# A change to a kernel

A Trainium2 kernel in Tile for eight cores. Each change is traced through the code before it is run; then its result is given, and at the end why.

## The inputs

From the reference program:

~~~python
kernel_name = 'mk_xattn_ffn_d1_seqx_r2_c568e7'
~~~

The reference program's inputs, by name, type and shape, before any split over the cores:

~~~text
x: bfloat16 [8, 512, 512]
ctx_1024: bfloat16 [8, 512, 512]
L0_xattn_Wq: bfloat16 [512, 512]
L0_xattn_bq: bfloat16 [512]
L0_xattn_Wk: bfloat16 [512, 512]
L0_xattn_bk: bfloat16 [512]
L0_xattn_Wv: bfloat16 [512, 512]
L0_xattn_bv: bfloat16 [512]
L0_xattn_Wo: bfloat16 [512, 512]
L0_xattn_bo: bfloat16 [512]
L0_ffn_w_gate: bfloat16 [1536, 512]
L0_ffn_w_up: bfloat16 [1536, 512]
L0_ffn_w_down: bfloat16 [512, 1536]
~~~

## The kernel

This version passes the check below. Parts that the changes do not touch are left out, as marked.

~~~python
import numpy as np
import concourse.bass as bass
from concourse import mybir, bass_isa
from concourse.libnrt import PhysicalAddress, get_dma_mask_from_physical, logical_to_physical_core_id
F32 = mybir.dt.float32
BF = mybir.dt.bfloat16
# ... lines 7 to 12 stand in the diff
ALL = [list(range(8))]
ROWS = ("core_a", "core_b", "hbm")
S, E, NH, D = 512, 512, 16, 32
def input_shard_spec():
    return {
        "x": (ROWS, None, None),
        "ctx_1024": (ROWS, None, None),
        "L0_ffn_w_gate": (ROWS, None),
# ... lines 21 to 23 left out
def _tables():
# ... lines 25 to 27 left out
    emb = np.concatenate([f, f], axis=-1)
    cos = np.tile(np.cos(emb).T, (4, 1))
    sin = np.tile(np.sin(emb).T, (4, 1))
    ident = np.eye(128)
# ... lines 32 to 38 left out
    for e in range(128):
        sel[e, 0, e // 32] = sel[e, 1, 4 + e // 32] = 1.0
    pairs = np.zeros((128, 32))
    for h in range(8):
        pairs[h, h % 4 // 2] = 1.0
    return np.concatenate([ident, rot, sel.reshape(128, 16), pairs, cos, sin], axis=1).astype(ml_dtypes.bfloat16)
class Plan:
    def __init__(self):
# ... lines 47 to 55 stand in the diff
            seen.add(name)
            fn(e)
        assert len(seen) == len(self.tasks)
ORDER = """
n1:V n0:V n3:V bp:T g0:V g3:V g1:V n2:V sd0:A ri0:V g2:V xn0:V sd1:A xn1:V fx0:T et:A
ri1:V bpe:V fx1:T fe0:V Pk0:T fe1:V xn2:V xn3:V fx2:T Qk0:A fx3:T fe2:V fe3:V Sk0:V Pq0:T T1k0:V
T2k0:V Rk0:T Qq0:A Ak0:V T2q0:V Sq0:V Rq0:T T1q0:V N0:T Aq0:V Pq1:T NT0:V MB201:T NU0:V Qq1:A MA00:T
H0:T V3:T da0:V T2q1:G HE0:V Sq1:V XB201:A da1:V V0:T VE3:V XA00:A LB201:G da2:V MB200:T VE0:A Rq1:T
da3:V LA00:G MB101:T XB200:A ea1:V Pk1:T ds:V T1q1:G XB101:A ea0:V MB100:T dq1:G Aq1:V Fo1:T Qk1:A Fo3:T
MA01:T es:V dq3:G Eo1:A V2:T Eo3:V XA01:A T2k1:V dq0:G T1k1:V Rk1:T XB100:A Sk1:V dq2:G Fo0:T Ak1:V
N1:T VE2:A LA01:G dc:V MA10:T MB110:T Eo0:A NT1:V dm2:G Pk2:T NU1:V dm3:G H1:T Pq2:T Qk2:A HE1:V
dm0:G XA10:A T1k2:V Fo2:T dm1:G T2k2:V V1:T XB110:A Eo2:V Sk2:V eq0:G w10:T Qq2:A VE1:V LB200:G w11:T
w1e0:A MB111:T T1q2:V eq1:G Sq2:V Rk2:T w1e1:A MA11:T T2q2:V N2:T LA10:G Ak2:V XB111:A Rq2:T ec:V Pk3:T
NT2:V em2b:G XA11:A em1b:G Aq2:V em0b:G em3a:G AM00:T Qk3:A NU2:V MB210:T em3b:G DN00:V MA21:T em0a:G DR00:V
XB210:A H2:T AD00:V Pq3:T LA11:G HE2:V T1k3:V XA21:A Sk3:V em2a:G AM10:T T2k3:V em1a:G MB121:T Qq3:A DN10:V
LA21:G DR10:V w2:T XB121:A AD10:V MB120:T T1q3:G w2e:V AT00:T Rk3:T Sq3:V XB120:A AT10:T AE00:V MA20:T slab:G
AE10:V N3:T LB210:G Ak3:V XA20:A MB211:T NT3:V AM01:T XB211:A LA20:G T2q3:V MB220:T DN01:V NU3:V Rq3:T DR01:V
XB220:A LB211:G H3:T MB221:T AD01:V HE3:V Aq3:V AT01:T XB221:A AM20:T LB220:G AE01:V MA30:T DN20:V AM11:T DR20:V
LB221:G XA30:A AD20:V AT20:T DN11:V MA31:T DR11:V LA30:G AE20:V MB130:T XA31:A AD11:V O1s:T AT11:T XB130:A LA31:G
MB230:T AE11:V O10:T O11:T XB230:A O12:T AM30:T MB131:T DN30:V LB230:G DR30:V MB231:T XB131:A AD30:V AM21:T AT30:T
XB231:A O0s:T DN21:V AE30:V DR21:V O00:T AD21:V O01:T LB231:G root:A O13:T AT21:T O02:T B1:V O03:T AM31:T
# ... lines 77 to 82 stand in the diff
    V, A, G, T = nc.vector, nc.scalar, nc.gpsimd, nc.tensor
    out = outs[0]
    pid = nc.partition_id()
    table = nc.inline_tensor(_tables(), "xattn_tables")
    with tc.sbuf_pool(name="keep", bufs=1) as keep:
        consts = keep.tile([128, 1328], BF, name="consts")
        ident = consts[:, 0:128]
        rot = consts[:, 128:256]
# ... lines 91 to 94 left out
        ones = keep.tile([128, 128], BF, name="ones")
        x1 = keep.tile([128, 4, 512], F32, name="x1")
        xn2T = [keep.tile([128, 512], BF, name=f"xqT{h}") for h in range(4)]
        wall = keep.tile([128, 8, 2304], BF, name="wall")
        w1all, w2all = wall[:, :, 0:1536], wall[:, :, 1536:2304]
        w1b = keep.tile([128, 4, 8, 128], BF, name="w1b")
        xn2 = keep.tile([128, 4, 512], BF, name="xn2")
        mx1 = keep.tile([128, 4], F32, name="mx1")
        def exchange(src, k, name):
            loc = keep.tile([128, 1], F32, name=f"loc_{name}")
            V.tensor_reduce(out=loc[:], in_=src, axis=AX.X, op=OP.max)
            got = keep.tile([128, 8], F32, name=f"got_{name}")
# ... lines 107 to 110 left out
            one = keep.tile([128, 1], F32, name=f"one_{name}")
            V.tensor_reduce(out=one[:], in_=got[:], axis=AX.X, op=OP.max)
            top = keep.tile([128, 1], F32, name=f"top_{name}")
            G.partition_all_reduce(top[:], one[:], 128, bass_isa.ReduceOp.max)
            return top
        def send_max(src, name):
            loc = keep.tile([128, 1], F32, name=f"loc_{name}")
            if src is not None:
                V.tensor_reduce(out=loc[:], in_=src, axis=AX.X, op=OP.max)
            got = keep.tile([128, 8], F32, name=f"got_{name}")
            return loc, got
        def send(loc, got, name):
            with tc.collective(replica_groups=ALL, shared_outs=[got[:]], sems=1, stream=name) as cc:
                (recv,) = cc.sems
                inc = cc.remote_dma_broadcast_einops(got[:], loc[:], remote_sem=recv, repeat="R p f -> S p (R f)")
                cc.wait_inc(recv, inc, acquire=[got[:]], expected_ns=1200)
        def receive(got, name):
            one = keep.tile([128, 1], F32, name=f"one_{name}")
            V.tensor_reduce(out=one[:], in_=got[:], axis=AX.X, op=OP.max)
            top = keep.tile([128, 1], F32, name=f"top_{name}")
            G.partition_all_reduce(top[:], one[:], 128, bass_isa.ReduceOp.max)
            return top
        def qscale(top, factor, name):
            sc = keep.tile([128, 1], F32, name=f"sc_{name}")
            if factor is None:
                V.tensor_scalar(out=sc[:], in0=top[:], scalar1=1.0 / 32767.0, scalar2=1e-12, op0=OP.mult, op1=OP.max)
            else:
                V.tensor_scalar(out=sc[:], in0=top[:], scalar1=factor[:, 0:1], scalar2=1.0 / 32767.0, op0=OP.mult, op1=OP.mult)
                V.tensor_scalar(out=sc[:], in0=sc[:], scalar1=1e-12, scalar2=None, op0=OP.max)
            inv = keep.tile([128, 1], F32, name=f"inv_{name}")
            V.reciprocal(out=inv[:], in_=sc[:])
            if factor is not None:
                V.tensor_scalar(out=inv[:], in0=inv[:], scalar1=factor[:, 0:1], scalar2=None, op0=OP.mult)
            return sc, inv
        with tc.sbuf_pool(name="att", bufs=1) as sb, tc.sbuf_pool(name="pw", bufs=3) as pw, tc.psum_pool(name="ps", bufs=2) as ps, tc.manual_schedule(engines={mybir.EngineType.PE, mybir.EngineType.DVE, mybir.EngineType.Activation, mybir.EngineType.Pool}):
# ... lines 146 to 151 left out
            G.memset(bo[:], 0.0)
# ... lines 153 to 161 left out
            for i, n in enumerate(("q", "k", "v")):
# ... lines 163 to 180 left out
            eps = keep.tile([128, 1], F32, name="eps")
            V.memset(eps[:], 1e-5)
            dummy = keep.tile([128, 1], F32, name="dummy")
            A.activation(dummy[:], eps[:], AF.Sqrt)
            bias = sb.tile([128, 3, 4], F32, name="bias")
            wm = ps.tile([128, 2, 512], F32, name="wm", tag="s")
# ... lines 187 to 189 left out
            def evac(eng, out, in_):
                if eng is A:
                    A.copy(out, in_)
# ... lines 193 to 196 left out
            def flip(src, b, name, tag="o"):
                tp = ps.tile([128, 4, 128], BF, name=f"tp_{name}{b}", tag=tag)
                for h in range(4):
                    T.transpose(tp[:, h, :], src[:, b, h * 128:(h + 1) * 128], ident)
                return tp
# ... lines 202 to 204 left out
            def project_v_mm(t):
                pv = ps.tile([128, 512], F32, name=f"pv{t}", tag="w")
# ... lines 207 to 209 left out
            def project_v_evac(t, eng):
                evac(eng, vv[:, t, :, 0:32], pvs[t][:].rearrange("p (h d) -> p h d", d=32))
# ... lines 212 to 215 left out
            def proj_mm(n, et):
                src, bi = srcs[n]
# ... lines 218 to 238 left out
            neg = sb.tile([8, 128], BF, name="neg")
            V.memset(neg[:], -1.04 * 0.5 / np.sqrt(D))
            sqs, bounds = {}, {}
            def square(n, et, eng):
                sq = pw.tile([128, 512], BF, name=f"sq{n}{et}", tag=f"sq{n}", bufs=1)
# ... lines 244 to 251 left out
            def norms_top(et):
                top = sb.tile([8, 1], F32, name=f"top{et}")
# ... lines 254 to 315 left out
            def attend_den(et, half):
                po = pos[et, half]
                dn = den[:, 2 * et + half].rearrange("p (a b) c -> p a b c", a=2)
# ... lines 319 to 335 left out
            def attend_bias(et, half, eng):
                dst, src = attT[:, et, 256 * half:256 * half + 256], pts[et, half][:].rearrange("p a b -> p (a b)")
# ... lines 338 to 400 left out
                be = sb.tile([128, 1], F32, name="be")
# ... lines 402 to 451 left out
            class Dequant:
                def __init__(self, raw, nb, name):
                    self.w, self.nb, self.name = raw.rearrange("p (b c) -> p b c", c=32), nb, name
                    self.am, self.sc, self.iv = (sb.tile([128, nb, 1], F32, name=f"{t}{name}") for t in ("am", "wsc", "wiv"))
                    self.qi = sb.tile([128, nb, 32], I16, name=f"wq{name}")
                    self.qf = sb.tile([128, nb, 32], BF, name=f"wf{name}")
                    self.dq = sb.tile([128, nb, 32], BF, name=f"dq{name}")
                    self.flat = self.dq[:].rearrange("p b c -> p (b c)")
                def amax(self, b0):
                    V.tensor_reduce(out=self.am[:, b0:b0 + 12].rearrange("p b c -> p (b c)"), in_=self.w[:, b0:b0 + 12], axis=AX.X, op=OP.max, apply_absolute_value=True)
                def scale(self):
                    V.tensor_scalar(out=self.sc[:], in0=self.am[:], scalar1=1.0 / 7.0, scalar2=1e-12, op0=OP.mult, op1=OP.max)
                    V.reciprocal(out=self.iv[:], in_=self.sc[:])
# ... lines 465 to 470 left out
            def gather_slab(dst, slab, name):
                with tc.collective(replica_groups=ALL, shared_outs=[dst[:]], sems=1, stream=name) as cc:
                    (recv,) = cc.sems
                    inc = cc.remote_dma_broadcast_einops(dst[:], slab[:], remote_sem=recv, repeat="R p f -> S p R f")
                    cc.wait_inc(recv, inc, acquire=[dst[:]])
            def slab1_T(hp):
                tp = ps.tile([128, 2, 3, 128], BF, name=f"tw{hp}", tag="o")
# ... lines 478 to 482 left out
            def slab2_T():
                tp = ps.tile([128, 12, 64], BF, name="tw2", tag="o")
# ... lines 485 to 490 left out
            sd = sb.tile([128, 4], F32, name="sd")
# ... lines 492 to 506 left out
            def flip_bias():
                bp = ps.tile([128, 12], BF, name="bp", tag="w")
                T.transpose(bp[:], braw[:], ident[0:12, 0:12])
                return bp
            warm_pe(11)
            plan = Plan()
            engs = {"T": T, "A": A, "V": V, "G": G}
            tiles = {}
            def do(fn, *args):
                return lambda e: fn(*args)
            def step(key, fn):
                def run(e):
                    tiles[key] = fn()
                return run
            def move(dst, key, view=None):
                def run(e):
                    src = tiles[key][:]
                    evac(engs[e], dst, src if view is None else src.rearrange(view[0], **view[1]))
                return run
            def add_norm():
                plan.add("bp", "T", step("bp", flip_bias))
                plan.add("bpe", "V", move(bias[:].rearrange("p a b -> p (a b)"), "bp"), deps=["bp"])
                for h in range(2):
# ... lines 530 to 532 left out
                    plan.add(f"sd{h}", "A", do(in_root, h), deps=[f"g{2 * h}", f"g{2 * h + 1}"])
                    plan.add(f"ri{h}", "V", do(in_rstd, h), deps=[f"sd{h}"])
                    for i in (2 * h, 2 * h + 1):
                        plan.add(f"xn{i}", "V", do(in_norm, i), deps=[f"ri{h}"])
                        plan.add(f"fx{i}", "T", step(f"fx{i}", lambda i=i: flip(xn, i, "x")), deps=[f"xn{i}"])
                        plan.add(f"fe{i}", "VA", move(xnT[:, :, 128 * i:128 * i + 128], f"fx{i}"), deps=[f"fx{i}"])
                plan.add("et", "A", do(exp_table), deps=["sd0", "sd1"])
            def add_proj(et):
                for n in ("k", "q"):
                    plan.add(f"P{n}{et}", "T", do(proj_mm, n, et), deps=[f"Rk{et - 1}", f"Rq{et - 1}"] if et else ["fe0", "fe1", "fe2", "fe3"] if n == "q" else [])
                    plan.add(f"Q{n}{et}", "A", do(proj_evac, n, et), deps=[f"P{n}{et}", "bpe"])
                    for w, (wn, tab) in enumerate((("t2", sin), ("t1", cos))):
                        plan.add(f"T{2 - w}{n}{et}", "VG", (lambda n, wn, tab: lambda e: rot_mul(n, et, wn, tab, engs[e]))(n, wn, tab), deps=[f"Q{n}{et}"])
                    plan.add(f"S{n}{et}", "VG", (lambda n: lambda e: square(n, et, engs[e]))(n), deps=[f"Q{n}{et}"] + ([f"N{et - 1}"] if et else []))
# ... lines 547 to 553 left out
            def add_scores(et):
                for piece, tm, ta in (("A", 0.31, 0.79), ("B1", 0.43, 1.0), ("B2", 0.31, 0.79)):
                    for pr in range(2):
                        m = f"M{piece}{et}{pr}"
                        plan.add(m, "T", do(scores_mm, et, piece, pr), deps=[f"Ak{et}", f"Aq{et}"])
                        x_ = f"X{piece}{et}{pr}"
                        plan.add(x_, "A", do(scores_exp, et, piece, pr), deps=[m, f"HE{et}", "et"])
                        if piece != "B1":
                            plan.add(f"L{piece}{et}{pr}", "G", do(causal_mask, et, piece, pr), deps=[x_])
            def add_attend(et, half):
# ... lines 564 to 570 left out
                plan.add(f"AE{k}", "VA", (lambda e: attend_bias(et, half, engs[e])), deps=[f"AT{k}"])
            def add_dequant():
                for c in range(4):
                    plan.add(f"da{c}", "V", do(d1.amax, 12 * c))
                plan.add("ds", "V", do(d1.scale), deps=[f"da{c}" for c in range(4)])
                for c in range(4):
                    plan.add(f"dq{c}", "G", do(d1.quant, 12 * c), deps=["ds"])
                plan.add("dc", "V", do(d1.clamp), deps=[f"dq{c}" for c in range(4)])
                for c in range(4):
                    plan.add(f"dm{c}", "G", do(d1.mul, 12 * c, 12 * c, 12), deps=["dc"])
                for c in range(2):
                    plan.add(f"ea{c}", "V", do(d2.amax, 12 * c))
                plan.add("es", "V", do(d2.scale), deps=["ea0", "ea1"])
                for c in range(2):
                    plan.add(f"eq{c}", "G", do(d2.quant, 12 * c), deps=["es"])
                plan.add("ec", "V", do(d2.clamp), deps=["eq0", "eq1"])
                for r in range(4):
                    plan.add(f"em{r}a", "G", do(d2.mul, 4 * r, 6 * r, 4), deps=["ec"])
                    plan.add(f"em{r}b", "G", do(d2.mul, 16 + 2 * r, 6 * r + 4, 2), deps=["ec"])
                for hp in range(2):
                    plan.add(f"w1{hp}", "T", step(f"w1{hp}", lambda hp=hp: slab1_T(hp)), deps=[f"dm{c}" for c in range(4)])
                    plan.add(f"w1e{hp}", "VA", move(slab1[:, hp * 768:hp * 768 + 768], f"w1{hp}", ("p a b c -> p (a b c)", {})), deps=[f"w1{hp}"])
                plan.add("w2", "T", step("w2", slab2_T), deps=[f"em{r}{c}" for r in range(4) for c in "ab"])
                plan.add("w2e", "VA", move(slab2, "w2", ("p a b -> p (a b)", {})), deps=["w2"])
                plan.add("slab", "G", do(gather_slab, wall, slab, "w"), deps=["w1e0", "w1e1", "w2e"])
            def add_out():
                for b in range(4):
                    plan.add(f"Fo{b}", "T", step(f"Fo{b}", lambda b=b: flip(wo, b, "wo")))
                    plan.add(f"Eo{b}", "AV", move(wT["o"][:, :, 128 * b:128 * b + 128], f"Fo{b}"), deps=[f"Fo{b}"])
                for half in range(2):
                    for sbk in range(2):
                        i = 2 * half + sbk
                        last = [f"A{n}3" for n in "kq"] + [f"VE{t}" for t in range(4)] + [f"AE2{half}"] if half == 0 else ["MB231", f"AE2{half}"]
                        plan.add(f"O{i}s", "T", do(out_acc, half, (), True, False, (sbk,)), deps=last)
# ... lines 605 to 608 left out
                exps = [f"X{p}{et}{pr}" for p in ("A", "B1", "B2") for et in range(4) for pr in range(2)]
                plan.add("root", "A", do(sqrt_table), deps=exps)
                for half in range(2):
# ... lines 612 to 614 left out
                    for i in (a_, b_):
                        plan.add(f"y{i}", "AV", (lambda i: lambda e: out_norm(i, engs[e]))(i), deps=[f"rr{half}"])
                        plan.add(f"z{i}", "V", do(out_max, i), deps=[f"y{i}"])
                        plan.add(f"k{i}", "AV", (lambda i: lambda e: keep_x1(i, engs[e]))(i), deps=[f"y{i}"])
                plan.add("far", "V", do(far_rows), deps=[f"AD{et}{h}" for et in range(4) for h in range(2)])
                plan.add("cnt", "T", step("cnt", count_far), deps=["far", "O33"])
                plan.add("flag", "V", lambda e: V.tensor_copy(out=flag[:], in_=tiles["cnt"][:]), deps=["cnt"])
            def add_v():
                for t in range(4):
                    plan.add(f"V{t}", "T", do(project_v_mm, t))
                    plan.add(f"VE{t}", "VA", (lambda t: lambda e: project_v_evac(t, engs[e]))(t), deps=[f"V{t}"])
# ... lines 626 to 628 left out
            add_proj(0)
            add_scores(0)
            add_v()
            for et in range(1, 4):
                add_proj(et)
                add_scores(et)
            for et in range(4):
                for half in range(2):
# ... lines 637 to 643 stand in the diff
            for par in range(2):
                src = w1all.rearrange("p (k two) (hg c) -> p k two hg c", two=2, c=192)[:, :, par, :, 128:192]
                G.tensor_copy(out=w1b[:, :, :, par * 64:par * 64 + 64], in_=src)
            with tc.If(nc.values_load(flag[0:1, 0:1], min_val=0, max_val=128) > 0):
                attention_with_max()
            top = exchange(mx1[:], 4, "x")
            pT = []
            for h in range(4):
                p = ps.tile([128, 512], BF, name=f"pT{h}", tag="w" if h % 2 else "o")
# ... lines 653 to 658 stand in the diff
                if h % 2 == 0:
                    V.tensor_scalar(out=qi[:], in0=pT[h][:], scalar1=ix[:, 0:1], scalar2=None, op0=OP.mult)
                    V.tensor_copy(out=xn2T[h][:], in_=qi[:])
# ... lines 662 to 679 stand in the diff
                o_ = h * 384 + off
# ... lines 681 to 697 stand in the diff
                        self.last = ap
# ... lines 699 to 910 stand in the diff
                    root = PhysicalAddress.from_phys(logical_to_physical_core_id(arm.logical - rank, arm.node_id_4, trn_type="TRN2"), node_id=arm.node_id_4)
                    if rank == 0:
                        cc.wait_entry_barrier(synchronizes=[t[:] for t in yall])
                        total = sum(bin(get_dma_mask_from_physical(logical_to_physical_core_id(arm.logical + r, arm.node_id_4, trn_type="TRN2"), root.phys)).count("1") for r in range(1, 8))
                        for i in range(4):
                            cc.wait_inc(cc.sems[i], total, acquire=[yall[i][:]], expected_ns=2000)
                    else:
                        mask = get_dma_mask_from_physical(arm.pa.phys, root.phys)
                        for i in range(4):
                            cc.remote_dma(yall[i][:, rank - 1, :], ys[i][:], remote_sem=cc.sems[i], pid=root.pnc, routing_id=root.rid, dma_engine_mask=mask)
            with tc.If(pid == 0):
                for i in range(4):
                    nc.sync.dma_start(out=out[1:8, i * 128:(i + 1) * 128, :].rearrange("r p f -> p r f"), in_=yall[i][:])
~~~

## The check

Each version is built for the chip and then run in the instruction-level simulator with its race detector on. The run must end, and the outputs must be finite and agree with the reference within bounds. A version can fail by a data race, a semaphore race, a deadlock, NaN or inf, wrong values, a read of memory that it has not written, or a refusal by the build. The simulator fills memory that was never written with NaN and refuses most reads of bytes that still belong to an earlier tile. Tile gives a tile its slot at its first write; tiles of one tag take their slots in the order in which the code first writes them, while other ready work may be reordered; a deadlock over slots is found when the kernel is built.

## Change 1, to the kernel above

~~~diff
--- before.py
+++ after.py
@@ -7,6 +7,7 @@
 F16 = mybir.dt.float16
 I16 = mybir.dt.int16
 U16 = mybir.dt.uint16
+I32 = mybir.dt.int32
 AF = mybir.ActivationFunctionType
 OP = mybir.AluOpType
 AX = mybir.AxisListType
@@ -47,9 +48,9 @@
         self.tasks = {}
     def add(self, name, engines, fn, deps=()):
         self.tasks[name] = (engines, fn, deps)
-    def emit(self):
+    def emit(self, order):
         seen = set()
-        for word in ORDER.split():
+        for word in order.split():
             name, e = word.split(":")
             engines, fn, deps = self.tasks[name]
             assert e in engines and name not in seen and all(d in seen for d in deps), word
@@ -77,6 +78,21 @@
 AE21:V B0:V O3s:T DN31:V C1:V C0:V DR31:V O30:T rs0:A AD31:V O31:T O32:T rr0:V AT31:T far:V y1:A
 O2s:T AE31:V O20:T y0:A O33:T z1:V O21:T O22:T k1:A B3:V O23:T k0:A cnt:T B2:V C3:V C2:V
 z0:V rs1:A rr1:V flag:V y2:V y3:A z2:V k3:A k2:A z3:V
+"""
+FFN_ORDER = """
+g0:T sx32k:V g1:T ag0:V cg0:A g2:T ag1:V gp0:V cg1:A g3:T ag2:V gp1:V cg2:A g4:T ag3:V gp2:V
+cg3:A g5:T ag4:V g6:T ag5:V cg4:A gp3:V u0:T cg5:A ag6:V gp4:V cg6:A lg:V gp5:V sdg:G u1:T
+au0:V ong:V gtop:V cu0:A tpg:G u2:T flg:V au1:V ing:V sg:V cu1:A ig:V u3:T sgu:V qg5:V qg0:V
+qg4:A qg2:V qg3:V sgk:V qg1:A tq:V au2:V u4:T ts:A si2:A au3:V cu2:A tu:V u5:T sq2:V tf:V
+au4:V ta:G cu3:A u6:T low:V si1:A au5:V au6:V si5:A sq1:V lu:V neg:V sdu:G si3:A gm1:V sdh:G
+sq5:V onh:V si4:A onu:V gm5:V tph:G tpu:G flh:V gm2:V si0:A inh:V flu:V sq3:V inu:V cu4:A s3u:V
+gm3:V iu:V s3k:V cu5:A sq0:V qu1:V qu2:A gm0:V ih:V sq4:V qu0:A q31:V q30:V q33:A pr1:V pr0:V
+cu6:A ab1:V gm4:V q32:A ab0:V qu3:V q34:A om0:V pr2:V om1:V qu5:A pr3:V hold:V ab2:V ab3:V qu4:A
+om2:V pr4:V q35:A om3:V pr5:V ab4:A om4:V wk0:T ab5:V wk1:T om5:V wk2:T lo:V sdo:G wk3:T wk4:T
+ono:V tpo:G wk5:T flo:V wk6:T ino:V s4:V wk7:T i4:V dq00:V dq01:A dq12:V dc00:V dq02:A dc12:V dm00:T
+dq31:V dc01:A dc02:V dc31:V dq20:V dq22:A dm01:T dq10:V dq32:A dc20:V dc22:V dc10:V dq30:A dc32:V dm02:T dq11:V
+dq21:A dc11:V dc30:A dc21:V dm10:T y0:V dm11:T dm12:T dm20:T y1:V dm21:T dm22:T dm30:T y2:V dm31:T dm32:T
+y3:V
 """
 def kernel(tc, ins, outs):
     nc = tc.nc
@@ -637,7 +653,7 @@
                     add_attend(et, half)
             add_dequant()
             add_out()
-            plan.emit()
+            plan.emit(ORDER)
             warm = keep.tile([128, 1], F32, name="warm")
             G.tensor_copy(out=warm[:], in_=slab[:, 0:1])
             G.partition_all_reduce(warm[:], warm[:], 128, bass_isa.ReduceOp.max)
@@ -653,6 +669,9 @@
                 for i in range(4):
                     T.transpose(p[:, i * 128:(i + 1) * 128], xn2[:, i, h * 128:(h + 1) * 128], ident)
                 pT.append(p)
+            idle = ps.tile([128, 512], F32, name="idle", tag="s")
+            for j in range(4):
+                T.matmul(idle[:], lhsT=xn2[:, 0, 0:128], rhs=xn2[:, 0, :], start=True, stop=True)
             sx, ix = qscale(top, None, "x")
             for h in range(4):
                 qi = sb.tile([128, 512], I16, name=f"xi{h}")
@@ -662,18 +681,28 @@
                 else:
                     A.activation(qi[:], pT[h][:], AF.Copy, scale=ix[:, 0:1])
                     V.tensor_copy(out=xn2T[h][:], in_=qi[:])
-        with tc.sbuf_pool(name="ffn", bufs=1) as sb, tc.sbuf_pool(name="ft", bufs=2) as ft, tc.psum_pool(name="pf", bufs=4) as pf, tc.manual_schedule(engines={mybir.EngineType.DVE, mybir.EngineType.Activation}):
+        with tc.sbuf_pool(name="ffn", bufs=1) as sb, tc.sbuf_pool(name="ft", bufs=3) as ft, tc.psum_pool(name="pf", bufs=4) as pf, tc.manual_schedule(engines={mybir.EngineType.PE, mybir.EngineType.DVE, mybir.EngineType.Activation, mybir.EngineType.Pool}):
             NP = 6
             yall = [sb.tile([128, 7, 512], BF, name=f"yall{i}") for i in range(4)]
             g_raw = sb.tile([128, 12, 512], BF, name="g_raw")
             u_raw = sb.tile([128, 12, 512], BF, name="u_raw")
-            o = sb.tile([128, 12, 512], BF, name="o")
-            mg = sb.tile([128, NP], F32, name="mg")
-            mu = sb.tile([128, NP + 1], F32, name="mu")
-            loc2 = sb.tile([128, 2], F32, name="loc2")
+            o = u_raw
+            ob = sb.tile([128, 4, 12, 128], BF, name="ob")
+            ys = [sb.tile([128, 512], BF, name=f"y{i}") for i in range(4)]
+            mg = sb.tile([128, 7], F32, name="mg")
+            mu = sb.tile([128, 7], F32, name="mu")
             pre = sb.tile([128, 1], F32, name="pre")
             V.memset(pre[:], 0.0)
             A.activation(pre[:], pre[:], AF.Sigmoid)
+            low = sb.tile([128, 1], I32, name="low")
+            tl = {}
+            def column(name, dt=F32):
+                return keep.tile([128, 1], dt, name=name)
+            cols = {n: column(n) for n in ("sx32k", "s32g", "rg", "ig", "sg", "sgu", "sgk", "tf", "gtop", "loc_h", "s32u", "ru", "iu", "s32h", "rh", "ih", "s3u", "s3k", "s32o", "ro", "i4", "s4", "m4", "top_g", "top_u", "top_h", "top_o", "one_g", "one_u", "one_h", "one_o", "loc_g", "loc_u", "loc_o")}
+            tq, ts, tu = column("tq", I16), column("ts", F16), column("tu", U16)
+            gots = {n: keep.tile([128, 8], F32, name=f"got_{n}") for n in "guho"}
+            def c_(n):
+                return cols[n][:, 0:1]
             def dpos(b):
                 return (b % 4) * 2 + b // 4 if b < 8 else (4 + b % 2) * 2 + (b - 8) // 2
             def lhs(off, b, h):
@@ -681,17 +710,29 @@
                 if b < 8:
                     return w1all[:, b, o_:o_ + 128]
                 return w1b[:, b - 8, 2 * h + off // 192, :]
-            def mms(off, pr, name):
-                p = pf.tile([128, 2, 512], F32, name=f"{name}{pr}", tag="p")
-                for c in range(2):
-                    for h in range(4):
-                        T.matmul(p[:, c, :], lhsT=lhs(off, 2 * pr + c, h), rhs=xn2T[h][:], start=(h == 0), stop=(h == 3))
-                return p
             def pair(t, pr):
                 return t[:, 2 * pr:2 * pr + 2, :]
+            def blocks(j):
+                return range(2 * j, 2 * j + 2) if j < 5 else range(j + 5, j + 6)
+            def mms(m, j):
+                bl = blocks(j)
+                p = pf.tile([128, len(bl), 512], F32, name=f"{m}{j}", tag="p")
+                for c, b in enumerate(bl):
+                    for h in range(4):
+                        T.matmul(p[:, c, :], lhsT=lhs(0 if m == "g" else 192, b, h), rhs=xn2T[h][:], start=(h == 0), stop=(h == 3))
+                tl[m, j] = p
+            def amax(m, j):
+                V.tensor_reduce(out=(mg if m == "g" else mu)[:, j:j + 1], in_=tl[m, j][:], axis=AX.XY, op=OP.max, apply_absolute_value=True)
+            def copy(m, j, eng):
+                bl = blocks(j)
+                dst = (g_raw if m == "g" else u_raw)[:, bl[0]:bl[-1] + 1, :]
+                if eng is V:
+                    V.tensor_copy(out=dst, in_=tl[m, j][:])
+                else:
+                    A.copy(dst, tl[m, j][:])
             class Running:
-                def __init__(self, name, op):
-                    self.op, self.last, self.n = op, None, 0
+                def __init__(self, name):
+                    self.last, self.n = None, 0
                     self.bufs = [sb.tile([128, 2, 512], BF, name=f"{name}{i}") for i in range(2)]
                 def add(self, ap):
                     if self.last is None:
@@ -699,212 +740,174 @@
                         return
                     nxt = self.bufs[self.n % 2][:]
                     self.n += 1
-                    V.tensor_tensor(out=nxt, in0=self.last, in1=ap, op=self.op)
+                    V.tensor_tensor(out=nxt, in0=self.last, in1=ap, op=OP.max)
                     self.last = nxt
                 def finish(self, out):
                     t = self.bufs[self.n % 2]
-                    V.tensor_tensor(out=t[:, 0, :], in0=self.last[:, 0, :], in1=self.last[:, 1, :], op=self.op)
-                    V.tensor_tensor(out=t[:, 1, 0:256], in0=t[:, 0, 0:256], in1=t[:, 0, 256:512], op=self.op)
-                    V.tensor_reduce(out=out, in_=t[:, 1, 0:256], axis=AX.X, op=self.op)
-            def scaled(t, name, s32, fac, top):
-                V.tensor_scalar(out=s32[:], in0=top, scalar1=fac, scalar2=32767e-12, op0=OP.mult, op1=OP.max)
-                V.reciprocal(out=t[:], in_=s32[:])
-            def column(name):
-                return keep.tile([128, 1], F32, name=name)
-            gpos = Running("gpos", OP.max)
+                    V.tensor_tensor(out=t[:, 0, :], in0=self.last[:, 0, :], in1=self.last[:, 1, :], op=OP.max)
+                    V.tensor_tensor(out=t[:, 1, 0:256], in0=t[:, 0, 0:256], in1=t[:, 0, 256:512], op=OP.max)
+                    V.tensor_reduce(out=out, in_=t[:, 1, 0:256], axis=AX.X, op=OP.max)
+            gpos, omax = Running("gpos"), Running("omax")
+            def scale(eng, out, in_, s):
+                if eng is A:
+                    A.activation(out, in_, AF.Copy, scale=s)
+                elif eng is G:
+                    G.tensor_scalar(out=out, in0=in_, scalar1=s, scalar2=1.0, op0=OP.mult, op1=OP.mult)
+                else:
+                    V.tensor_scalar(out=out, in0=in_, scalar1=s, scalar2=None, op0=OP.mult)
+            def times(out, in_, s, k=None):
+                if k is None:
+                    V.tensor_scalar(out=c_(out), in0=c_(in_), scalar1=s, scalar2=None, op0=OP.mult)
+                else:
+                    V.tensor_scalar(out=c_(out), in0=c_(in_), scalar1=s, scalar2=k, op0=OP.mult, op1=OP.mult)
+            def floor32(n, fac):
+                V.tensor_scalar(out=c_(f"s32{n}"), in0=c_(f"top_{n}"), scalar1=c_(fac), scalar2=32767e-12, op0=OP.mult, op1=OP.max)
+            def inverse(n):
+                V.reciprocal(out=c_(f"r{n}"), in_=c_(f"s32{n}"))
+            def top(n):
+                G.partition_all_reduce(cols[f"top_{n}"][:], cols[f"one_{n}"][:], 128, bass_isa.ReduceOp.max)
+            def one(n):
+                V.tensor_reduce(out=c_(f"one_{n}"), in_=gots[n][:], axis=AX.X, op=OP.max)
+            def gate_q(pr, eng):
+                tl["qg", pr] = ft.tile([128, 2, 512], I16, name=f"qg{pr}", tag="q", bufs=9)
+                scale(eng, tl["qg", pr][:], pair(g_raw, pr), c_("ig"))
+            def gate_sig(pr):
+                tl["sig", pr] = ft.tile([128, 2, 512], F16, name=f"sig{pr}", tag="sig")
+                A.activation(tl["sig", pr][:], tl["qg", pr][:], AF.Sigmoid, scale=c_("sg"))
+            def gate_sq(pr, eng):
+                tl["sq", pr] = ft.tile([128, 2, 512], U16, name=f"sq{pr}", tag="sq")
+                scale(eng, tl["sq", pr][:], tl["sig", pr][:], 65536.0)
+            def gate_mul(pr):
+                V.tensor_tensor(out=pair(g_raw, pr), in0=tl["qg", pr][:], in1=tl["sq", pr][:], op=OP.mult)
+            def top_q(e):
+                V.tensor_scalar(out=tq[:], in0=c_("gtop"), scalar1=c_("ig"), scalar2=None, op0=OP.mult)
+            def top_sig(e):
+                A.activation(ts[:], tq[:], AF.Sigmoid, scale=c_("sg"))
+            def top_sq(e):
+                V.tensor_scalar(out=tu[:], in0=ts[:], scalar1=65536.0, scalar2=None, op0=OP.mult)
+            def top_mul(e):
+                V.tensor_tensor(out=c_("tf"), in0=tq[:], in1=tu[:], op=OP.mult)
+            def top_all(e):
+                G.partition_all_reduce(cols["loc_h"][:], cols["tf"][:], 128, bass_isa.ReduceOp.max)
+            def top_low(e):
+                V.tensor_scalar(out=low[:], in0=c_("loc_h"), scalar1=c_("sgu"), scalar2=0.28, op0=OP.mult, op1=OP.is_lt)
+            def negative_side(e):
+                with tc.If(nc.values_load(low[0:1, 0:1], min_val=0, max_val=1) > 0):
+                    view = ob[:].rearrange("p i b c -> p i (b c)")
+                    sig, sq, pg = view[:, 0, 0:1024].bitcast(F16), view[:, 1, 0:1024].bitcast(U16), view[:, 2, 0:1024]
+                    for pr in range(NP):
+                        qg = tl["qg", pr][:].rearrange("p a f -> p (a f)")
+                        A.activation(sig, qg, AF.Sigmoid, scale=c_("sg"))
+                        V.tensor_scalar(out=sq, in0=sig, scalar1=65536.0, scalar2=None, op0=OP.mult)
+                        V.tensor_tensor(out=pg, in0=qg, in1=sq, op=OP.mult)
+                        V.tensor_reduce(out=c_("gtop"), in_=pg, axis=AX.X, op=OP.min)
+                        V.scalar_tensor_tensor(out=c_("loc_h"), in0=c_("gtop"), scalar=-1.0, in1=c_("loc_h"), op0=OP.mult, op1=OP.max)
+            def up_q(pr, eng):
+                tl["qu", pr] = ft.tile([128, 2, 512], I16, name=f"qu{pr}", tag="q", bufs=9)
+                scale(eng, tl["qu", pr][:], pair(u_raw, pr), c_("iu"))
+            def gate_q3(pr, eng):
+                tl["q3", pr] = ft.tile([128, 2, 512], I16, name=f"q3{pr}", tag="q3")
+                scale(eng, tl["q3", pr][:], pair(g_raw, pr), c_("ih"))
+            def prod(pr):
+                V.tensor_tensor(out=pair(o, pr), in0=tl["q3", pr][:], in1=tl["qu", pr][:], op=OP.mult)
+            def prod_abs(pr, eng):
+                tl["ab", pr] = ft.tile([128, 2, 512], BF, name=f"ab{pr}", tag="ab", bufs=2)
+                if eng is A:
+                    A.activation(tl["ab", pr][:], pair(o, pr), AF.Abs)
+                else:
+                    V.tensor_scalar(out=tl["ab", pr][:].bitcast(U16), in0=pair(o, pr).bitcast(U16), scalar1=0x7FFF, scalar2=None, op0=OP.bitwise_and)
+            def awake(j):
+                if j == 0:
+                    tl["awake"] = pf.tile([128, 512], F32, name="awake", tag="p")
+                T.matmul(tl["awake"][:], lhsT=ident, rhs=o[:, 11, :], start=True, stop=True)
+            def down_q(i, t, eng):
+                tl["q4", i, t] = ft.tile([128, 4, 128], I16, name=f"q4{i}{t}", tag="q4", bufs=4)
+                scale(eng, tl["q4", i, t][:], o[:, 4 * t:4 * t + 4, i * 128:i * 128 + 128], c_("i4"))
+            def down_c(i, t, eng):
+                dst = ob[:, i, 4 * t:4 * t + 4]
+                if eng is A:
+                    A.copy(dst, tl["q4", i, t][:])
+                else:
+                    V.tensor_copy(out=dst, in_=tl["q4", i, t][:])
+            def down_mm(i, t):
+                if t == 0:
+                    tl["dn", i] = pf.tile([128, 512], F32, name=f"dn{i}", tag="p")
+                for b in range(4 * t, 4 * t + 4):
+                    T.matmul(tl["dn", i][:], lhsT=ob[:, i, b, :], rhs=w2all[:, :, dpos(b) * 64:dpos(b) * 64 + 64], start=(b == 0), stop=(b == 11))
+            def down_y(i):
+                V.scalar_tensor_tensor(out=ys[i][:], in0=tl["dn", i][:], scalar=c_("s4"), in1=x1[:, i, :], op0=OP.mult, op1=OP.add)
+                nc.sync.dma_start(out=out[0, i * 128:(i + 1) * 128, :], in_=ys[i][:])
+            def on(fn, pr):
+                return lambda e: fn(pr, engs[e])
+            plan = Plan()
+            def add_max(n, src, fac):
+                plan.add(f"l{n}", "V", do(V.tensor_reduce, c_(f"loc_{n}"), src, AX.X, OP.max) if n in "gu" else do(omax.finish, c_("loc_o")), deps=tl["deps"])
+                add_far(n, fac, f"l{n}")
+            def add_far(n, fac, dep):
+                plan.add(f"sd{n}", "G", do(send, cols[f"loc_{n}"], gots[n], n), deps=[dep])
+                plan.add(f"on{n}", "V", do(one, n), deps=[f"sd{n}"])
+                plan.add(f"tp{n}", "G", do(top, n), deps=[f"on{n}"])
+                plan.add(f"fl{n}", "V", do(floor32, n, fac), deps=[f"tp{n}"] + ([] if fac == "sx" else ["sgu"] if n == "h" else ["s3u"]))
+                plan.add(f"in{n}", "V", do(inverse, n), deps=[f"fl{n}"])
+            cols["sx"] = sx
+            J = range(7)
+            for m in "gu":
+                for j in J:
+                    plan.add(f"{m}{j}", "T", do(mms, m, j), deps=[f"{m}{j - 1}"] if j else [] if m == "g" else ["g6"])
+                    plan.add(f"a{m}{j}", "V", do(amax, m, j), deps=[f"{m}{j}"])
+                    plan.add(f"c{m}{j}", "AV", (lambda m, j: lambda e: copy(m, j, engs[e]))(m, j), deps=[f"a{m}{j}"])
+            def copied(m, pr):
+                return [f"c{m}{pr}"] if pr < 5 else [f"c{m}5", f"c{m}6"]
+            plan.add("sx32k", "V", do(times, "sx32k", "sx", 32767.0))
             for pr in range(NP):
-                p = mms(0, pr, "g")
-                A.copy(pair(g_raw, pr), p[:])
-                V.tensor_reduce(out=mg[:, pr:pr + 1], in_=p[:], axis=AX.XY, op=OP.max, apply_absolute_value=True)
-                if pr < NP - 1:
-                    gpos.add(pair(g_raw, pr))
-            locg, gotg = send_max(mg[:], "g")
-            send(locg, gotg, "g")
-            sx32k = column("sx32k")
-            V.tensor_scalar(out=sx32k[:], in0=sx[:], scalar1=32767.0, scalar2=None, op0=OP.mult)
-            gpos.add(pair(g_raw, NP - 1))
-            topg = receive(gotg, "g")
-            s32g, rg, ig, sg = column("s32g"), column("rg"), column("ig"), column("sg")
-            scaled(rg, "g", s32g, sx[:, 0:1], topg[:])
-            V.tensor_scalar(out=ig[:], in0=rg[:], scalar1=sx32k[:, 0:1], scalar2=None, op0=OP.mult)
-            V.tensor_scalar(out=sg[:], in0=s32g[:], scalar1=1.0 / 32767.0, scalar2=None, op0=OP.mult)
-            qgs, sigs = {}, {}
-            def gate_q(pr):
-                qg = ft.tile([128, 2, 512], I16, name=f"qg{pr}", tag="qg", bufs=4)
-                if pr in (0, 1, 3):
-                    V.tensor_scalar(out=qg[:], in0=pair(g_raw, pr), scalar1=ig[:, 0:1], scalar2=None, op0=OP.mult)
-                else:
-                    A.activation(qg[:], pair(g_raw, pr), AF.Copy, scale=ig[:, 0:1])
-                qgs[pr] = qg
-            def gate_sig(pr):
-                sig = ft.tile([128, 2, 512], F16, name=f"sig{pr}", tag="sig", bufs=3)
-                A.activation(sig[:], qgs[pr][:], AF.Sigmoid, scale=sg[:, 0:1])
-                sigs[pr] = sig
-            gmin = Running("gmin", OP.min)
-            sqs = {}
-            def gate_sq(pr):
-                sq = ft.tile([128, 2, 512], U16, name=f"sq{pr}", tag="sq")
-                V.tensor_scalar(out=sq[:], in0=sigs[pr][:], scalar1=65536.0, scalar2=None, op0=OP.mult)
-                sqs[pr] = sq
-            def gate_mul(pr):
-                V.tensor_tensor(out=pair(g_raw, pr), in0=qgs[pr][:], in1=sqs[pr][:], op=OP.mult)
-            def gate_min(pr):
-                gmin.add(pair(g_raw, pr))
-            def up(pr):
-                p = mms(192, pr, "u")
-                V.tensor_reduce(out=mu[:, pr:pr + 1], in_=p[:], axis=AX.XY, op=OP.max, apply_absolute_value=True)
-                A.copy(pair(u_raw, pr), p[:])
-            tq = keep.tile([128, 1], I16, name="tq")
-            ts = keep.tile([128, 1], F16, name="ts")
-            tu = keep.tile([128, 1], U16, name="tu")
-            tf = column("tf")
-            gtop = column("gtop")
-            gate_q(0)
-            gate_q(1)
-            gate_sig(0)
-            up(0)
-            gate_sig(1)
-            gpos.finish(gtop[:])
-            gate_sq(0)
-            gate_q(2)
-            V.tensor_scalar(out=tq[:], in0=gtop[:], scalar1=ig[:, 0:1], scalar2=None, op0=OP.mult)
-            up(1)
-            A.activation(ts[:], tq[:], AF.Sigmoid, scale=sg[:, 0:1])
-            gate_sig(2)
-            gate_mul(0)
-            gate_sq(1)
-            V.tensor_scalar(out=tu[:], in0=ts[:], scalar1=65536.0, scalar2=None, op0=OP.mult)
-            gate_q(3)
-            up(2)
-            gate_sig(3)
-            V.tensor_tensor(out=tf[:], in0=tq[:], in1=tu[:], op=OP.mult)
-            gate_mul(1)
-            gate_sq(2)
-            gate_min(0)
-            gate_q(4)
-            up(3)
-            gate_sig(4)
-            gate_mul(2)
-            gate_min(1)
-            gate_q(5)
-            up(4)
-            gate_sq(3)
-            gate_sig(5)
-            up(5)
-            gate_mul(3)
-            locu, gotu = send_max(mu[:, 0:NP], "u")
-            send(locu, gotu, "u")
-            gate_min(2)
-            gate_sq(4)
-            gate_min(3)
-            gate_mul(4)
-            topu = receive(gotu, "u")
-            s32u, ru, iu = column("s32u"), column("ru"), column("iu")
-            gate_sq(5)
-            gate_min(4)
-            gate_mul(5)
-            gate_min(5)
-            gm = column("gm")
-            loch, goth = send_max(None, "h")
-            gmin.finish(gm[:])
-            V.scalar_tensor_tensor(out=loch[:], in0=gm[:], scalar=-1.0, in1=tf[:], op0=OP.mult, op1=OP.max)
-            send(loch, goth, "h")
-            scaled(ru, "u", s32u, sx[:, 0:1], topu[:])
-            V.tensor_scalar(out=iu[:], in0=ru[:], scalar1=sx32k[:, 0:1], scalar2=None, op0=OP.mult)
-            sgu, sgk = column("sgu"), column("sgk")
-            V.tensor_scalar(out=sgu[:], in0=sg[:], scalar1=1.0 / 65536.0, scalar2=None, op0=OP.mult)
-            V.tensor_scalar(out=sgk[:], in0=sgu[:], scalar1=32767.0, scalar2=None, op0=OP.mult)
-            s32h, rh, ih = column("s32h"), column("rh"), column("ih")
-            qus, q3s, abss = {}, {}, {}
-            def up_q(pr, eng):
-                qu = ft.tile([128, 2, 512], I16, name=f"qu{pr}", tag="qu", bufs=6)
-                if eng is V:
-                    V.tensor_scalar(out=qu[:], in0=pair(u_raw, pr), scalar1=iu[:, 0:1], scalar2=None, op0=OP.mult)
-                else:
-                    A.activation(qu[:], pair(u_raw, pr), AF.Copy, scale=iu[:, 0:1])
-                qus[pr] = qu
-            def gate_q3(pr, eng):
-                q3 = ft.tile([128, 2, 512], I16, name=f"q3{pr}", tag="q3", bufs=3)
-                if eng is V:
-                    V.tensor_scalar(out=q3[:], in0=pair(g_raw, pr), scalar1=ih[:, 0:1], scalar2=None, op0=OP.mult)
-                else:
-                    A.activation(q3[:], pair(g_raw, pr), AF.Copy, scale=ih[:, 0:1])
-                q3s[pr] = q3
-            omax = Running("omax", OP.max)
-            m4 = sb.tile([128, 2], F32, name="m4")
-            def prod(pr):
-                V.tensor_tensor(out=pair(o, pr), in0=q3s[pr][:], in1=qus[pr][:], op=OP.mult)
-            def prod_abs(pr):
-                ab = ft.tile([128, 2, 512], BF, name=f"ab{pr}", tag="ab", bufs=3)
-                A.activation(ab[:], pair(o, pr), AF.Abs)
-                abss[pr] = ab
-            def prod_max(pr):
-                omax.add(abss[pr][:])
-            up_q(0, V)
-            up_q(1, A)
-            up_q(2, V)
-            up_q(3, A)
-            toph = receive(goth, "h")
-            scaled(rh, "h", s32h, sgu[:, 0:1], toph[:])
-            V.tensor_scalar(out=ih[:], in0=rh[:], scalar1=sgk[:, 0:1], scalar2=None, op0=OP.mult)
-            gate_q3(0, V)
-            gate_q3(1, A)
-            prod(0)
-            gate_q3(2, V)
-            prod_abs(0)
-            prod(2)
-            up_q(4, A)
-            prod(1)
-            prod_abs(2)
-            gate_q3(3, V)
-            prod(3)
-            prod_abs(1)
-            prod_max(0)
-            up_q(5, V)
-            gate_q3(4, V)
-            prod(4)
-            prod_abs(3)
-            prod_max(2)
-            gate_q3(5, V)
-            prod(5)
-            prod_abs(4)
-            prod_max(1)
-            V.tensor_reduce(out=m4[:, 0:1], in_=pair(o, NP - 1), axis=AX.XY, op=OP.max, apply_absolute_value=True)
-            prod_max(3)
-            prod_max(4)
-            omax.finish(m4[:, 1:2])
-            loco, goto_ = send_max(m4[:], "o")
-            send(loco, goto_, "o")
-            s3u, s3k = column("s3u"), column("s3k")
-            V.tensor_scalar(out=s3u[:], in0=s32h[:], scalar1=s32u[:, 0:1], scalar2=1.0 / (32767.0 * 32767.0), op0=OP.mult, op1=OP.mult)
-            V.tensor_scalar(out=s3k[:], in0=s3u[:], scalar1=32767.0, scalar2=None, op0=OP.mult)
-            s32o, ro, i4, s4 = column("s32o"), column("ro"), column("i4"), column("s4")
-            top4 = receive(goto_, "o")
-            scaled(ro, "o", s32o, s3u[:, 0:1], top4[:])
-            V.tensor_scalar(out=i4[:], in0=ro[:], scalar1=s3k[:, 0:1], scalar2=None, op0=OP.mult)
-            ob = sb.tile([128, 4, 12, 128], BF, name="ob")
-            ys = [sb.tile([128, 512], BF, name=f"y{i}") for i in range(4)]
-            def quant_o(i):
-                c = slice(i * 128, i * 128 + 128)
-                q4 = ft.tile([128, 12, 128], I16, name=f"q4{i}", tag="q4")
-                step = 4 if i == 0 else 12
-                for b0 in range(0, 12, step):
-                    V.tensor_scalar(out=q4[:, b0:b0 + step], in0=o[:, b0:b0 + step, c], scalar1=i4[:, 0:1], scalar2=None, op0=OP.mult)
-                    if i == 0:
-                        V.tensor_copy(out=ob[:, i, b0:b0 + step], in_=q4[:, b0:b0 + step])
-                    else:
-                        A.copy(ob[:, i, b0:b0 + step], q4[:, b0:b0 + step])
-            quant_o(0)
-            V.tensor_scalar(out=s4[:], in0=s32o[:], scalar1=1.0 / 32767.0, scalar2=None, op0=OP.mult)
-            quant_o(1)
+                plan.add(f"gp{pr}", "V", (lambda pr: lambda e: gpos.add(pair(g_raw, pr)))(pr), deps=copied("g", pr) + ([f"gp{pr - 1}"] if pr else []))
+            plan.add("gtop", "V", do(gpos.finish, c_("gtop")), deps=["gp5"])
+            tl["deps"] = [f"ag{j}" for j in J]
+            add_max("g", mg[:], "sx")
+            plan.add("ig", "V", lambda e: times("ig", "rg", c_("sx32k")), deps=["ing", "sx32k"])
+            plan.add("sg", "V", do(times, "sg", "s32g", 1.0 / 32767.0), deps=["flg"])
+            plan.add("sgu", "V", do(times, "sgu", "sg", 1.0 / 65536.0), deps=["sg"])
+            plan.add("sgk", "V", do(times, "sgk", "sgu", 32767.0), deps=["sgu"])
+            for pr in range(NP):
+                plan.add(f"qg{pr}", "VA", on(gate_q, pr), deps=copied("g", pr) + ["ig"])
+                plan.add(f"si{pr}", "A", do(gate_sig, pr), deps=[f"qg{pr}", "sg"])
+                plan.add(f"sq{pr}", "V", on(gate_sq, pr), deps=[f"si{pr}"])
+                plan.add(f"gm{pr}", "V", do(gate_mul, pr), deps=[f"sq{pr}", f"gp{min(pr + 1, 5)}"])
+            plan.add("tq", "V", top_q, deps=["gtop", "ig"])
+            plan.add("ts", "A", top_sig, deps=["tq", "sg"])
+            plan.add("tu", "V", top_sq, deps=["ts"])
+            plan.add("tf", "V", top_mul, deps=["tu"])
+            plan.add("ta", "G", top_all, deps=["tf"])
+            plan.add("low", "V", top_low, deps=["ta", "sgu"])
+            plan.add("neg", "V", negative_side, deps=["low"] + [f"qg{pr}" for pr in range(NP)])
+            add_far("h", "sgu", "neg")
+            plan.add("ih", "V", lambda e: times("ih", "rh", c_("sgk")), deps=["inh", "sgk"])
+            tl["deps"] = [f"au{j}" for j in J]
+            add_max("u", mu[:], "sx")
+            plan.add("iu", "V", lambda e: times("iu", "ru", c_("sx32k")), deps=["inu", "sx32k"])
+            plan.add("s3u", "V", lambda e: times("s3u", "s32h", c_("s32u"), 1.0 / (32767.0 * 32767.0)), deps=["flh", "flu"])
+            plan.add("s3k", "V", do(times, "s3k", "s3u", 32767.0), deps=["s3u"])
+            for pr in range(NP):
+                plan.add(f"qu{pr}", "VA", on(up_q, pr), deps=copied("u", pr) + ["iu"])
+                plan.add(f"q3{pr}", "VA", on(gate_q3, pr), deps=[f"gm{pr}", "ih"])
+                plan.add(f"pr{pr}", "V", do(prod, pr), deps=[f"q3{pr}", f"qu{pr}"])
+                plan.add(f"ab{pr}", "AV", on(prod_abs, pr), deps=[f"pr{pr}"])
+                plan.add(f"om{pr}", "V", (lambda pr: lambda e: omax.add(tl["ab", pr][:]))(pr), deps=[f"ab{pr}"] + ([f"om{pr - 1}"] if pr else []))
+            plan.add("hold", "V", do(int), deps=["om1"])
+            tl["deps"] = ["om5"]
+            for j in range(8):
+                plan.add(f"wk{j}", "T", do(awake, j), deps=["pr5"] + ([f"wk{j - 1}"] if j else ["u6"]))
+            add_max("o", None, "s3u")
+            plan.add("i4", "V", lambda e: times("i4", "ro", c_("s3k")), deps=["ino", "s3k"])
+            plan.add("s4", "V", do(times, "s4", "s32o", 1.0 / 32767.0), deps=["flo"])
             for i in range(4):
-                if i < 2:
-                    quant_o(i + 2)
-                p = pf.tile([128, 512], F32, name=f"dn{i}", tag="p")
-                for b in range(12):
-                    T.matmul(p[:], lhsT=ob[:, i, b, :], rhs=w2all[:, :, dpos(b) * 64:dpos(b) * 64 + 64], start=(b == 0), stop=(b == 11))
-                V.scalar_tensor_tensor(out=ys[i][:], in0=p[:], scalar=s4[:, 0:1], in1=x1[:, i, :], op0=OP.mult, op1=OP.add)
-                nc.scalar.dma_start(out=out[0, i * 128:(i + 1) * 128, :], in_=ys[i][:])
+                for t in range(3):
+                    k = f"{i}{t}"
+                    plan.add(f"dq{k}", "VA", (lambda i, t: lambda e: down_q(i, t, engs[e]))(i, t), deps=["i4"])
+                    plan.add(f"dc{k}", "VA", (lambda i, t: lambda e: down_c(i, t, engs[e]))(i, t), deps=[f"dq{k}"])
+                    plan.add(f"dm{k}", "T", do(down_mm, i, t), deps=[f"dc{k}", "wk7"] + ([f"dm{i}{t - 1}"] if t else [f"dm{i - 1}2"] if i else []))
+                plan.add(f"y{i}", "V", do(down_y, i), deps=[f"dm{i}2", "s4"])
+            plan.emit(FFN_ORDER)
             with tc.collective(replica_groups=ALL, shared_outs=[t[:] for t in yall], sems=4, stream="y") as cc:
                 for arm in tc.SwitchCoreId([mybir.EngineType.Pool], n=512):
                     rank = arm.logical % 8
~~~

### Trace

1. The hunks, in order.
- `I32` is added.
- `emit(self, order)` takes the order string.
- `FFN_ORDER` is new.
- `plan.emit(ORDER)` is adjusted to match.
- `idle`, a PSUM tile of tag "s", gets four matmuls.
- The FFN pools change: `ft` bufs=3, and PE and Pool join the manual schedule. `o = u_raw`, `ob` and `ys` move up, `mg`/`mu` become 7 wide, `low` is I32, and `cols`/`gots` are columns in `keep`.
- `mms` works on 7 block groups through tag "p" (4 slots).
- `Running` becomes max only.
- The straight-line FFN becomes tasks on tags "q" (9), "sig"/"sq"/"q3" (3), "ab" (2), "q4" (4). `gmin` gives way to a conditional `negative_side`. `awake` matmuls are added, and the output DMA moves to `nc.sync`.

2. Does the order string satisfy the asserts? Each group has all its members once: g0-6, u0-6 with their a and c; gp0-5; l/sd/on/tp/fl/in for g, u, o; sd/on/tp/fl/in for h; six each of qg, si, sq, gm, qu, q3, pr, ab, om; wk0-7; twelve each of dq, dc, dm; y0-3; and the single scalars.
Tight dependencies: `gp5` needs cg5 and cg6, and the order is "cg6:A lg:V gp5:V". `s3u` needs flh and flu, both before it. `qu5` needs cu5 and cu6, and cu6 stands before ab1. `flo` needs s3u, long done. `hold` calls `int()`, which is harmless. `cols["sx"] = sx` is set before emit. The asserts hold.

3. Do PSUM slots deadlock? "p" is at most [128,2,512] F32, 4 KiB or two banks; four slots make 8 banks. The first-write sequence is g0-g6 (0-6), u0-u6 (7-13), awake (14), dn0-dn3 (15-18). g4 needs g0's readers, and ag0 and cg0 stand before it. u0 (7) needs cg3, before it. u4 (11) needs cu0; u5 needs cu1; u6 needs cu2: "cu2:A tu:V u5:T ... u6:T". awake needs cu3; dn0 needs cu4, dn1 cu5, dn2 cu6. dn3 needs awake free, and awake has only its eight writes, finished before dm00 through `wk7`. No cycle.

4. Is `blocks` right? j=0 gives 0,1; j=4 gives 8,9; j=5 gives range(10,11); j=6 gives range(11,12). All twelve blocks are covered, and `mg[:, 0:7]` is fully written by ag0..ag6 before `lg`. Each block has its own bank and a start on h==0, so one group's start does not clear the other's bits; the Trainium skill on PSUM limits that clear to one bank.

5. Tag "q", 9 slots: qg5, qg0, qg4, qg2, qg3, qg1, qu1, qu2, qu0, then qu3, qu5, qu4. The tenth, qu3, and then qu5 and qu4 need slots that are free: qg5's readers, si5, neg, gm5, are all before, and so are gm0 and gm4, since "gm4:V q32:A ab0:V qu3:V" puts both first. Closed.

6. sig: si2, si1, si5, si3 (needs sq2), si4 (needs sq1), si0 (needs sq5); each is ordered earlier. sq: sq2, sq1, sq5, then sq3, sq0, sq4, all three after gm1, gm5 and gm2. "gm5:V tph:G tpu:G flh:V gm2:V si0:A inh:V flu:V sq3:V" satisfies the tightest.

7. Tags "q3", "ab", "q4". q3: q31, q30, q33, q32 (after pr1), q34 (after pr0), q35 (after pr3): all ordered. ab has two slots: ab1, ab0, ab2, ab3, ab4, ab5. Does `omax.add` at om0 hold ab0 without reading it? Yes, `self.last = ap`, and om1 reads ab0 and ab1. ab2 and ab3 come after om1 and `hold`, ab4 after om2, ab5 after om3. Closed. q4 order: dq00, dq01, dq12, dq02, dq31 (dc00 done), dq20 (dc01), dq22 (dc12), dq10 (dc02), dq32 (dc31), dq30 (dc20), dq11 (dc22), dq21 (dc10). Each release precedes its reuse.

8. Does `o = u_raw` destroy unread up values? `prod(pr)` writes pair pr and depends on `qu{pr}`, the only later reader of raw pair pr. Pair 5 is blocks 10 and 11, copied by cu5 and cu6, both required by qu5. Other pairs occupy other columns. `awake` reads `o[:, 11, :]` after pr5. The alias is sound, and Tile tracks both names as one tile.

9. Does `gate_mul` overwrite g_raw before the running maximum has read it? gp0 only stores `pair(g_raw, 0)`, and gp1 reads it; gm{pr} depends on gp{min(pr+1,5)}. `finish` with n=5 uses bufs[1] while `last` is bufs[0], written at n=4. No overlap. omax has the same count, and om5 now includes pair 5, so dropping the separate `m4` reduction loses nothing.

10. Is the missing minimum still right? The silu of a negative input never goes below about -0.2785. `low` is (loc_h*sgu < 0.28). When the local positive maximum reaches 0.28, it is the absolute maximum. Otherwise the branch takes the minimum over all six qg pairs and folds it into loc_h. A negative gtop gives a negative tf, so the branch runs then too. tf comes from the maximum gate value, and the chain is monotone over positive inputs.

11. The branch itself. `low` is I32, filled on all partitions from an all-reduced `loc_h`, and `values_load` takes its first element. Scratch in `ob`: 1536 elements per i, with 1024 used and bitcast to 2-byte types of equal size. A writes `sig`, V reads it, and the next trip rewrites it; Tile orders those. If the branch is skipped, who writes `ob`? The twelve dc tasks, covering every i and t before their dm. All u matmuls stand before neg, and their releases too, so no slot wait spans the branch. Cores may diverge, but the branch holds no collective.

12. Can the exchanges deadlock or mix increments? Every core issues sdg, sdu, sdh, sdo in this order on Pool, each with its own stream and got tile. loc_g, loc_u, loc_h and loc_o are written before their sends. `onh` before `onu` on V waits on sdh, which follows sdu; sdu needs only lu, placed before neg. Pool's tph needs onh, which needs sdh. No loop.

13. Operand legality. Pool's `ta`, `tp*` touch SBUF only. The G arm of `scale` is never chosen: no VG task is in this plan. V's `prod_abs` masks 0x7FFF on U16 views of bf16; the Trainium skill on raw-bit mode says AND is exact there, and clearing bit 15 is the absolute value. `do(V.tensor_reduce, c_, src, AX.X, OP.max)` passes positionally in the same order in which the other calls name them: out, in_, axis, op. The signature is not printed, so a small doubt remains.

14. `idle`: one bank within a tag "s" slot that elsewhere holds [128,2,512]; xn2 is bf16 and already read by the transposes. Nothing reads it, so a repeated start only overwrites. Its slot frees after the last matmul.

15. Down projection: dn{i} starts at b==0 in t=0, and dm{i}{t} follows dm{i}{t-1}, so b runs 0..11 in order; `awake` sits in another slot, so it clears nothing. ob blocks come from dc{i}{t}, i4 from ino and s3k, s4 from flo before y. Space shrinks: `o` (12 KiB), one Running (4 KiB), and ft from 48 to 44 KiB; the added columns are small.

16. Weighing: no step left a fault. The riskiest new access is the in-place product over `u_raw`, closed by `deps=[f"q3{pr}", f"qu{pr}"]`; next are the two-slot "ab" tag, closed by om1 before ab2, and the branch scratch in `ob`. Remaining doubt lies in the builder's handling of the branch amid a manual schedule and in the positional call. The forecast is a pass.

Verdict before the run: it passes the check (chance of passing: 82 in 100).

### Result

The version passed the check.

## Why change 1 passed

A near version deadlocked:

~~~text
concourse.bass_interp.DeadlockException: Deadlock detected!
Tile nsig0_1646 (needed by I-1645, BassTileConditionalBlock from kernel.py::795) is waiting for a slot of tag 'sig' of pool 'ft' (bufs=3); only 1 of that tag's slots is held (by sig4_1607), but this control-flow block can't start until as many are free as its body uses.
If the tiles on a line above must be live at the same time, raise bufs= for their tag or give some of them another tag.
Core 0, ins I-1694, InstTensorCopy from kernel.py::732 deadlocked waiting for instruction I-1645, BassTileConditionalBlock from kernel.py::795 to start in instruction I-1694
[cut]
~~~

From that version to this one (the hunks that bear on the fault; 3 others are left out):

~~~diff
--- before.py
+++ after.py
@@ -82,15 +82,15 @@
 FFN_ORDER = """
 g0:T sx32k:V g1:T ag0:V cg0:A g2:T ag1:V gp0:V cg1:A g3:T ag2:V gp1:V cg2:A g4:T ag3:V gp2:V
-cg3:A g5:T ag4:V g6:T gp3:V cg4:A ag5:V u0:T ag6:V cg5:A gp4:V cg6:A lg:V gp5:V sdg:G u1:T
-au0:V ong:V gtop:V cu0:A tpg:G u2:T au1:V flg:V cu1:A ing:V sg:V u3:T ig:V sgu:V au2:V qg0:G
-sgk:V qg5:G tq:V cu2:A qg2:V qg4:V u4:T au3:V ts:A qg3:G si2:A tu:V qg1:G si4:A tf:V u5:T
-au4:V ta:G si0:A sq2:G u6:T low:V au5:V cu4:A sq0:G neg:V cu5:A au6:V sdh:G si1:A gm2:V lu:V
-onh:V gm0:V sq4:G cu6:A tph:G cu3:A gm4:V sdu:G flh:V sq1:V si3:A inh:V onu:V ih:V tpu:G gm1:V
-q32:G q30:A flu:V sq3:V inu:V s3u:V iu:V q31:G gm3:V si5:A qu1:V s3k:V qu0:V qu2:G pr1:V qu3:A
-pr0:V ab1:V sq5:G ab0:A pr2:V gm5:V q34:A q33:G om0:V om1:V qu4:G pr3:V ab2:A qu5:G hold:V pr4:V
-ab3:A om2:V q35:G ab4:A om3:V pr5:V om4:V wk0:T ab5:V wk1:T om5:V wk2:T lo:V sdo:G wk3:T wk4:T
-ono:V tpo:G wk5:T flo:V wk6:T ino:V s4:V i4:V wk7:T dq00:V dq01:A dq12:G dq22:V dc00:V dc22:V dc12:A
-dq10:G dm00:T dc01:V dq02:V dq30:G dq21:A dc10:V dc02:V dm01:T dq20:A dc21:V dq11:G dc30:V dq31:V dq32:A dc20:V
-dm02:T dc11:V dc31:A dc32:V dm10:T y0:V dm11:T dm12:T dm20:T y1:V dm21:T dm22:T dm30:T y2:V dm31:T dm32:T
+cg3:A g5:T ag4:V g6:T ag5:V cg4:A gp3:V u0:T cg5:A ag6:V gp4:V cg6:A lg:V gp5:V sdg:G u1:T
+au0:V ong:V gtop:V cu0:A tpg:G u2:T flg:V au1:V ing:V sg:V cu1:A ig:V u3:T sgu:V qg5:V qg0:V
+qg4:A qg2:V qg3:V sgk:V qg1:A tq:V au2:V u4:T ts:A si2:A au3:V cu2:A tu:V u5:T sq2:V tf:V
+au4:V ta:G cu3:A u6:T low:V si1:A au5:V au6:V si5:A sq1:V lu:V neg:V sdu:G si3:A gm1:V sdh:G
+sq5:V onh:V si4:A onu:V gm5:V tph:G tpu:G flh:V gm2:V si0:A inh:V flu:V sq3:V inu:V cu4:A s3u:V
+gm3:V iu:V s3k:V cu5:A sq0:V qu1:V qu2:A gm0:V ih:V sq4:V qu0:A q31:V q30:V q33:A pr1:V pr0:V
+cu6:A ab1:V gm4:V q32:A ab0:V qu3:V q34:A om0:V pr2:V om1:V qu5:A pr3:V hold:V ab2:V ab3:V qu4:A
+om2:V pr4:V q35:A om3:V pr5:V ab4:A om4:V wk0:T ab5:V wk1:T om5:V wk2:T lo:V sdo:G wk3:T wk4:T
+ono:V tpo:G wk5:T flo:V wk6:T ino:V s4:V wk7:T i4:V dq00:V dq01:A dq12:V dc00:V dq02:A dc12:V dm00:T
+dq31:V dc01:A dc02:V dc31:V dq20:V dq22:A dm01:T dq10:V dq32:A dc20:V dc22:V dc10:V dq30:A dc32:V dm02:T dq11:V
+dq21:A dc11:V dc30:A dc21:V dm10:T y0:V dm11:T dm12:T dm20:T y1:V dm21:T dm22:T dm30:T y2:V dm31:T dm32:T
 y3:V
 """
@@ -794,12 +794,12 @@
             def negative_side(e):
                 with tc.If(nc.values_load(low[0:1, 0:1], min_val=0, max_val=1) > 0):
+                    view = ob[:].rearrange("p i b c -> p i (b c)")
+                    sig, sq, pg = view[:, 0, 0:1024].bitcast(F16), view[:, 1, 0:1024].bitcast(U16), view[:, 2, 0:1024]
                     for pr in range(NP):
-                        sig = ft.tile([128, 2, 512], F16, name=f"nsig{pr}", tag="sig")
-                        sq = ft.tile([128, 2, 512], U16, name=f"nsq{pr}", tag="sq")
-                        A.activation(sig[:], tl["qg", pr][:], AF.Sigmoid, scale=c_("sg"))
-                        V.tensor_scalar(out=sq[:], in0=sig[:], scalar1=65536.0, scalar2=None, op0=OP.mult)
-                        pg = ft.tile([128, 2, 512], BF, name=f"npg{pr}", tag="ab", bufs=2)
-                        V.tensor_tensor(out=pg[:], in0=tl["qg", pr][:], in1=sq[:], op=OP.mult)
-                        V.tensor_reduce(out=c_("gtop"), in_=pg[:], axis=AX.XY, op=OP.min)
+                        qg = tl["qg", pr][:].rearrange("p a f -> p (a f)")
+                        A.activation(sig, qg, AF.Sigmoid, scale=c_("sg"))
+                        V.tensor_scalar(out=sq, in0=sig, scalar1=65536.0, scalar2=None, op0=OP.mult)
+                        V.tensor_tensor(out=pg, in0=qg, in1=sq, op=OP.mult)
+                        V.tensor_reduce(out=c_("gtop"), in_=pg, axis=AX.X, op=OP.min)
                         V.scalar_tensor_tensor(out=c_("loc_h"), in0=c_("gtop"), scalar=-1.0, in1=c_("loc_h"), op0=OP.mult, op1=OP.max)
             def up_q(pr, eng):
~~~

The easiest place to break is `negative_side`, which runs inside a `tc.If`. It needs scratch for a sigmoid, that sigmoid scaled by 65536 as U16, and a product, while gate tiles of the main order are still live across `neg:V`.

In the near version the scratch came from `ft`: `nsig0` to `nsig5` under tag `sig`, bufs=3. The message states the rule: the block cannot start until as many slots are free as its body uses. One slot was held, by `sig4`. The last reader of `sig4` is `sq4:G`, which follows `sdh:G`, and `sdh` depends on `neg`. The block waits for `sq4`, and `sq4` stands behind the block.

The passing version makes no new tile in the branch. `view = ob[:].rearrange(...)` cuts all three buffers out of `ob`, whose real data `down_c` writes much later. No other tile shares the slot of `ob`, so the block has none to wait for.

The new order alone would likely not have helped (not run). In it `si5:A` precedes `neg:V` and `sq5:V` follows it, so `sig5` is live there, and `sq2` and `sq1` are held too, since `gm2` and `gm1` come later.

On a chip. No chip run of this version is shown, and a pass in the simulator leaves that open.

The trace in hindsight. The forecast was right. Step 11 decided it by following the scratch into `ob` and its later `dc` writers, but it never asked what a branch that allocates tiles would need, so the cause was reached only in part.

Step 11 is also false in "and their releases too": `cu4`, `cu5` and `cu6` follow `neg:V`, and so does `sq5`, which releases `sig5`. Step 1 is false in "`mg`/`mu` become 7 wide": `mu` was `NP + 1`, already 7. Step 15 is false in "`awake` sits in another slot" for `dn3`: by step 3's own count `dn3` takes the slot that `awake` frees, which is harmless because `wk7` comes first and `dn3` starts afresh. The first-write sequences of steps 3 and 5 to 7 and the 48 and 44 KiB recount correctly.

The pass settles step 13's doubt over the positional `V.tensor_reduce` call, for the build and simulator, and step 16's over the builder's handling of the branch under a manual schedule.

To carry over. When a conditional block is placed in a hand-written order, compare the tiles its body allocates per tag with the slots still held there by tiles whose last reader comes after the block; scratch carved from a buffer that is not yet in use avoids that wait.
